# A change to a kernel

A Trainium2 kernel in Tile for eight cores. Each change is traced through the code before it is run; then its result is given, and at the end why.

## The inputs

From the reference program:

~~~python
kernel_name = 'mk_early_fusion_d1_tok_img1024_r4_bf4429'
~~~

The reference program's inputs, by name, type and shape, before any split over the cores:

~~~text
x: bfloat16 [64, 3, 96, 96]
txt: bfloat16 [64, 32, 256]
L0_tok_W: bfloat16 [768, 256]
L0_tok_b: bfloat16 [256]
L0_tok_class_token: bfloat16 [1, 1, 256]
L0_tok_pos_emb: bfloat16 [1, 37, 256]
L0_attn_W_Q: bfloat16 [256, 256]
L0_attn_W_K: bfloat16 [256, 256]
L0_attn_W_V: bfloat16 [256, 256]
L0_attn_W_O: bfloat16 [256, 256]
L0_ffn_w_gate: bfloat16 [8, 256]
L0_ffn_w_in: bfloat16 [8, 1024, 256]
L0_ffn_w_out: bfloat16 [8, 256, 1024]
~~~

## The kernel

This version passes the check below.

~~~python
import numpy as np
import ml_dtypes
from concourse import mybir, bass
from concourse.replica_groups import get_dma_mask_from_physical, logical_to_physical_core_id
from concourse.libnrt import PhysicalAddress
from concourse.bass import MemoryType
A = mybir.ActivationFunctionType
O = mybir.AluOpType
ET = mybir.EngineType
BF = mybir.dt.bfloat16
F32 = mybir.dt.float32
SH = ("core_a", "core_b", "hbm")
NTOK = 552
HT = 276
S = 69
QT_ = 138
TS = [128, 128, 128, 96, 72]
GR = [(0, 138), (138, 276), (276, 414), (414, 483), (483, 552)]
NT = len(TS)
TO = [sum(TS[:i]) for i in range(NT)]
NEG = -1e30
SAFE = 0.5
def input_shard_spec():
    return {
        "x": (SH, None, None, None),
        "txt": (SH, None, None),
        "L0_ffn_w_in": (SH, None, None),
        "L0_ffn_w_out": (SH, None, None),
    }
def _consts():
    bf = ml_dtypes.bfloat16
    cols = {}
    parts = []
    off = 0
    def put(name, arr):
        nonlocal off
        a = np.zeros((128, arr.shape[1]), np.float32)
        a[: arr.shape[0]] = arr
        cols[name] = (off, arr.shape[1])
        parts.append(a)
        off += arr.shape[1]
    eye = np.eye(128, dtype=np.float32)
    sel = np.zeros((39, 4, S), np.float32)
    for t in range(37):
        sel[t, :, t] = 1
    sel[37, :, 1:37] = 1
    sel[38, :, 0] = 1
    put("eye", eye)
    put("sel", sel.reshape(39, HT))
    hs = np.zeros((128, 8), np.float32)
    hs[np.arange(128), np.arange(128) // 16] = 1
    put("hsel", hs)
    put("hblk", hs @ hs.T)
    bm = np.zeros((80, 4, 4, S), np.float32)
    k = np.arange(S)[:, None]
    q = np.arange(S)[None, :]
    for rg in range(4):
        for sl in range(4):
            h = (sl // 2) * 8 + rg * 2 + sl % 2
            slope = 1.0 / 256.0 ** ((h + 1) / 16)
            bm[:S, rg, sl] = np.where(k <= q, slope * (k - q), NEG)
    bias = bm.reshape(80, 16 * S)
    decay = np.exp(bias)
    full = np.concatenate(parts, axis=1).astype(bf)
    msk = np.zeros((128, 2), np.float32)
    p = np.arange(128)
    msk[:, 0] = np.where((p // 16) % 2 == 0, 0.25, 0.0)
    msk[:, 1] = np.where((p // 16) % 2 == 1, 0.25, 0.0)
    return full, cols, bias.astype(bf), decay.astype(bf), msk
def kernel(tc, ins, outs):
    nc = tc.nc
    out = outs[0]
    cfull, ccol, cbias, cdecay, cmsk = _consts()
    ncol = cfull.shape[1]
    cdram = nc.inline_tensor(cfull, name="k_consts")
    mdram = nc.inline_tensor(cmsk, name="k_masks")
    bdram = nc.inline_tensor(cbias, name="k_bias")
    edram = nc.inline_tensor(cdecay, name="k_decay")
    groups = [list(range(8))]
    with (
        tc.sbuf_pool(name="sb", bufs=1) as sb,
        tc.sbuf_pool(name="wk", bufs=3) as wk,
        tc.sbuf_pool(name="slow", bufs=1) as slow,
        tc.tile_pool(name="scr", bufs=1, space=MemoryType.DRAM) as scr,
        tc.psum_pool(name="ps", bufs=1) as ps,
    ):
        def big():
            return ps.tile([128, 2, 512], F32, name="big", bufs=2)
        def mid(shape=(128, 512), dtype=F32):
            return ps.tile(list(shape), dtype, name="mid", bufs=4)
        xs = sb.tile([72, 2, 1536], BF, name="xs")
        wt = sb.tile([128, 6, 256], BF, name="wt")
        cst = sb.tile([128, ncol], BF, name="cst")
        dec = [sb.tile([80, n, 16 * S], BF, name=f"dec{n}") for n in (2, 6)]
        cen = sb.tile([128, 128], BF, name="cen")
        off = sb.tile([128, 128], BF, name="off")
        avg = sb.tile([128, 128], BF, name="avg")
        msk = sb.tile([128, 2], F32, name="msk")
        aug = sb.tile([39, 256], BF, name="aug")
        txt = sb.tile([128, 2, 256], BF, name="txt")
        wq = {n: sb.tile([128, 2, 256], BF, name=f"w{n}") for n in "QKVO"}
        wgn = sb.tile([8, 256], BF, name="wgn")
        win = sb.tile([128, 8, 256], BF, name="win")
        wout = sb.tile([128, 2, 1024], BF, name="wout")
        wall = sb.tile([128, 8, 512], BF, name="wall")
        every = [sb.tile([TS[i], 8, 256], BF, name=f"every{i}") for i in range(NT)]
        y = [sb.tile([TS[i], 256], BF, name=f"y{i}") for i in range(NT)]
        warm = sb.tile([128, 512], BF, name="warm")
        vb = sb.tile([S, 8, 16, 17], BF, name="vb")
        epsc = sb.tile([128, 1], F32, name="epsc")
        for half in range(2):
            nc.sync.dma_start(out=xs[:, half, :], in_=ins["x"][half * 4:half * 4 + 4].rearrange("b c (hp i) w -> (b c hp) (i w)", i=16))
        nc.scalar.dma_start(out=cst[:], in_=cdram[:, :])
        nc.scalar.dma_start(out=wt[:], in_=ins["L0_tok_W"].rearrange("(k p) e -> p k e", p=128))
        nc.scalar.preload_act_table_set("natural_log_exp_and_others")
        nc.scalar.dma_start(out=txt[:], in_=ins["txt"].rearrange("(g b) t e -> (b t) g e", g=2))
        nc.sync.dma_start(out=aug[0:37], in_=ins["L0_tok_pos_emb"][0])
        nc.sync.dma_start(out=aug[37:38], in_=ins["L0_tok_b"].rearrange("(o e) -> o e", o=1))
        nc.sync.dma_start(out=aug[38:39], in_=ins["L0_tok_class_token"][0])
        for n in "QKV":
            nc.sync.dma_start(out=wq[n][:], in_=ins[f"L0_attn_W_{n}"].rearrange("(c p) e -> p c e", p=128))
        nc.sync.dma_start(out=msk[:], in_=mdram[:, :])
        nc.sync.dma_start(out=wout[:], in_=ins["L0_ffn_w_out"][0].rearrange("(c p) h -> p c h", p=128))
        nc.sync.dma_start(out=win[:], in_=ins["L0_ffn_w_in"][0].rearrange("(c p) d -> p c d", p=128))
        nc.sync.dma_start(out=dec[0][:], in_=edram[:, :].unsqueeze(1).to_broadcast([80, 2, 16 * S]))
        nc.sync.dma_start(out=wq["O"][:], in_=ins["L0_attn_W_O"].rearrange("(c p) e -> p c e", p=128))
        nc.sync.dma_start(out=wgn[:], in_=ins["L0_ffn_w_gate"][:, :])
        nc.sync.dma_start(out=dec[1][:], in_=edram[:, :].unsqueeze(1).to_broadcast([80, 6, 16 * S]))
        nc.vector.memset(warm[:], 0.0)
        nc.vector.memset(epsc[:], 1e-5)
        ones8 = sb.tile([8, 1], BF, name="ones8")
        nc.vector.memset(ones8[:], 1.0)
        nc.vector.memset(off[:], -1.0 / 256)
        nc.vector.memset(avg[:], 1.0 / 256)
        nc.gpsimd.memset(vb[:, :, :, 16:17], 1.0)
        def C(name):
            o, n = ccol[name]
            return cst[:, o:o + n]
        eye = C("eye")
        wps = mid()
        def spin(n):
            for i in range(n):
                nc.tensor.matmul(wps[:, 0:128], lhsT=warm[:, 0:128], rhs=warm[:, 0:128], start=True, stop=True)
        spin(25)
        wT = {}
        def wtrans(n, eng):
            wT[n] = sb.tile([128, 2, 256], BF, name=f"wT{n}")
            tp = mid((128, 2, 256), BF)
            for k in range(2):
                for c in range(2):
                    nc.tensor.transpose(tp[:, k, c * 128:c * 128 + 128], wq[n][:, c, k * 128:k * 128 + 128], eye)
            (nc.scalar.copy if eng else nc.vector.tensor_copy)(wT[n][:], tp[:])
        hT = sb.tile([128, 2, NTOK], BF, name="hT")
        xT = sb.tile([128, 2, 2, 432], BF, name="xT")
        hps = [big(), big()]
        xp = sb.tile([72, 2, 6, 256], BF, name="xp")
        for bh in range(2):
            nc.vector.tensor_copy(
                xp[:, bh].rearrange("p w (i j) -> p w i j", j=16),
                xs[:, bh, :].rearrange("p (i w j) -> p w i j", i=16, j=16))
            for ih in range(2):
                tp = mid((128, 6, 72), BF)
                for wp in range(6):
                    nc.tensor.transpose(
                        tp[:, wp, :],
                        xp[:, bh, wp, ih * 128:ih * 128 + 128],
                        eye[0:72, 0:72])
                spin(5 if bh == 0 else 0)
                (nc.scalar.copy if ih else nc.vector.tensor_copy)(xT[:, bh, ih, :], tp[:].rearrange("p w c -> p (w c)"))
        nc.vector.tensor_tensor(out=cen[:], in0=eye, in1=off[:], op=O.add)
        for bh in range(2):
            for eh in range(2):
                es = slice(eh * 128, eh * 128 + 128)
                hv = hps[bh][:, eh, 0:HT].rearrange("p (b t) -> p b t", t=S)
                nc.tensor.matmul(hps[bh][:, eh, 0:HT], lhsT=aug[:, es], rhs=C("sel")[0:39], start=True, stop=False, skip_group_check=True)
                nc.tensor.matmul(
                    hv[:, :, 37:69],
                    lhsT=txt[:, bh, es], rhs=eye.rearrange("p (b t) -> p b t", t=32),
                    start=False, stop=False, skip_group_check=True)
                for ih in range(2):
                    for c in range(3):
                        nc.tensor.matmul(
                            hv[:, :, 1:37].rearrange("p b (h w) -> p w b h", w=6),
                            lhsT=wt[:, c * 2 + ih, es],
                            rhs=xT[:, bh, ih, :].rearrange("p (w b c h) -> p w b c h", w=6, b=4, c=3)[:, :, :, c, :],
                            start=False, stop=ih == 1 and c == 2, skip_group_check=True)
            nc.scalar.copy(out=hT[:, :, bh * HT:(bh + 1) * HT], in_=hps[bh][:, :, 0:HT])
            if bh == 0:
                for n in "QKV":
                    wtrans(n, n == "K")
        def layernorm(dst, lo, hi, lp, extra=None):
            sl = slice(lo, hi)
            n = hi - lo
            cps = lp[:, 0:2 * n].rearrange("p (m t) -> p m t", m=2)
            vps = lp[:, HT:HT + n]
            for m in range(2):
                for k in range(2):
                    nc.tensor.matmul(cps[:, m, :], lhsT=cen[:] if m == k else off[:], rhs=hT[:, k, sl], start=k == 0, stop=k == 1 and extra is None, skip_group_check=True)
                if extra is not None:
                    for k in range(2):
                        nc.tensor.matmul(cps[:, m, :], lhsT=extra[0][:, k, m * 128:m * 128 + 128], rhs=extra[1][:, k, sl], start=False, stop=k == 1, skip_group_check=True)
            sq = wk.tile([128, 2, QT_], BF, name="sq")
            nc.scalar.activation(out=sq[:, :, 0:n], in_=cps, func=A.Square)
            yield
            for k in range(2):
                nc.tensor.matmul(vps, lhsT=avg[:], rhs=sq[:, k, 0:n], start=k == 0, stop=k == 1, skip_group_check=True)
            lnv = wk.tile([128, QT_], F32, name="lnv")
            rst = wk.tile([128, QT_], F32, name="rst")
            nc.scalar.activation(out=lnv[:, 0:n], in_=vps, func=A.Ln, bias=epsc[:])
            nc.scalar.activation(out=rst[:, 0:n], in_=lnv[:, 0:n], func=A.Exp, scale=-0.5)
            nc.vector.tensor_tensor(out=dst[:, :, sl], in0=cps, in1=rst[:, 0:n].unsqueeze(1).to_broadcast([128, 2, n]), op=O.mult)
            yield
        xn = sb.tile([128, 2, NTOK], BF, name="xn")
        QT = sb.tile([128, 2, NTOK], BF, name="QT")
        KP = [sb.tile([128, 2, NTOK], BF, name=f"KP{i}") for i in range(2)]
        def qkv(q):
            sl = slice(q * QT_, (q + 1) * QT_)
            qk = []
            for n in "QK":
                p = mid((128, 2, QT_))
                qk.append(p)
                for m in range(2):
                    for k in range(2):
                        nc.tensor.matmul(p[:, m, :], lhsT=wT[n][:, k, m * 128:m * 128 + 128], rhs=xn[:, k, sl], start=k == 0, stop=k == 1, skip_group_check=True)
            nc.scalar.copy(out=QT[:, :, sl], in_=qk[0][:])
            for i in range(2):
                nc.vector.tensor_scalar(out=KP[i][:, :, sl], in0=qk[1][:], scalar1=msk[:, i:i + 1], scalar2=None, op0=O.mult)
            vps = mid((128, 2, 256))
            for i in range(2):
                b = q * 2 + i
                for k in range(2):
                    nc.tensor.matmul(vps[0:S, i, :], lhsT=xn[:, k, b * S:b * S + S], rhs=wT["V"][:, k, :], start=k == 0, stop=k == 1, skip_group_check=True)
            nc.scalar.copy(out=vb[:, q * 2:q * 2 + 2, :, 0:16], in_=vps[0:S].rearrange("p b (h d) -> p b h d", d=16))
        def decay(b):
            return dec[0][0:S, b, :] if b < 2 else dec[1][0:S, b - 2, :]
        def guard():
            gp = mid((128, 2, 2, 128))
            gm = sb.tile([128, 2, 2, 128], BF, name="gm")
            for j, n in enumerate("QK"):
                for m in range(2):
                    for k in range(2):
                        w = wT[n][:, k, m * 128:m * 128 + 128]
                        nc.tensor.matmul(gp[:, j, m, :], lhsT=w, rhs=w, start=k == 0, stop=k == 1, skip_group_check=True)
            nc.vector.tensor_tensor(out=gm[:].rearrange("p j m x -> p (j m) x"), in0=gp[:].rearrange("p j m x -> p (j m) x"), in1=C("hblk").unsqueeze(1).to_broadcast([128, 4, 128]), op=O.mult)
            yield
            pp = mid((128, 2, 2, 128))
            pm = sb.tile([128, 2, 2, 128], BF, name="pm")
            for j in range(2):
                for m in range(2):
                    nc.tensor.matmul(pp[:, j, m, :], lhsT=gm[:, j, m, :], rhs=gm[:, 1 - j, m, :], start=True, stop=True, skip_group_check=True)
            nc.scalar.copy(out=pm[:], in_=pp[:])
            yield
            p2 = mid((128, 2, 2, 128))
            ps2 = sb.tile([128, 2, 128], BF, name="ps2")
            pt2 = sb.tile([128, 2, 128], BF, name="pt2")
            for j in range(2):
                for m in range(2):
                    nc.tensor.matmul(p2[:, j, m, :], lhsT=pm[:, 1 - j, m, :], rhs=pm[:, j, m, :], start=True, stop=True, skip_group_check=True)
            nc.scalar.copy(out=ps2[:], in_=p2[:, 0])
            nc.vector.tensor_tensor(out=pt2[:], in0=p2[:, 1], in1=ps2[:], op=O.mult)
            yield
            tr = mid((128, 2, 128))
            for m in range(2):
                nc.tensor.matmul(tr[0:8, m, :], lhsT=C("hsel"), rhs=pt2[:, m, :], start=True, stop=True, skip_group_check=True)
            th = sb.tile([8, 2], F32, name="th")
            tb = sb.tile([8, 2], BF, name="tb")
            nc.vector.tensor_reduce(out=th[:], in_=tr[0:8], axis=mybir.AxisListType.X, op=O.add)
            nc.vector.tensor_scalar(out=tb[:], in0=th[:], scalar1=SAFE, scalar2=None, op0=O.is_le)
            yield
            cn = mid((128, 8))
            for m in range(2):
                nc.tensor.matmul(cn[0:1, 0:1], lhsT=tb[:, m:m + 1], rhs=ones8[:], start=m == 0, stop=m == 1, skip_group_check=True)
            nc.vector.tensor_copy(count[:], cn[0:1, 0:1])
            state.append(nc.gpsimd.value_load(count[:]))
            yield
        state = []
        count = sb.tile([1, 1], mybir.dt.int32, name="count")
        def rescue(q):
            sl = slice(q * QT_, (q + 1) * QT_)
            with tc.If(state[0] < 16):
                ks = slow.tile([128, 2, QT_], BF, name="ks")
                nc.gpsimd.tensor_tensor(out=ks[:], in0=KP[0][:, :, sl], in1=KP[1][:, :, sl], op=O.add)
                qd = scr.tile([256, QT_], BF, name="qd")
                kd = scr.tile([256, QT_], BF, name="kd")
                nc.gpsimd.dma_start(out=qd[:].rearrange("(c p) t -> p c t", p=128), in_=QT[:, :, sl])
                nc.gpsimd.dma_start(out=kd[:].rearrange("(c p) t -> p c t", p=128), in_=ks[:])
                md = scr.tile([1, 16 * S], F32, name="md")
                bq = slow.tile([80, 16 * S], BF, name="bq")
                base = slow.tile([S, 16], F32, name="base")
                nc.gpsimd.dma_start(out=bq[:], in_=bdram[:, :])
                nc.gpsimd.memset(base[:], float(np.e))
                for i in range(2):
                    qb = slow.tile([S, 16, 16, S], BF, name="qb")
                    kt = slow.tile([S, 16, 16], BF, name="kt")
                    s = slow.tile([S, 16, S], F32, name="s")
                    t = slow.tile([S, 16, S], F32, name="t")
                    mr = slow.tile([1, 16, S], F32, name="mr")
                    for c in range(2):
                        fs = slice(c * 128, c * 128 + 128)
                        for lo, hi in ((0, 64), (64, S)):
                            qsrc = qd[fs, i * S:i * S + S].rearrange("(o f) t -> o f t", o=1).to_broadcast([hi - lo, 128, S])
                            nc.gpsimd.dma_start(out=qb[lo:hi, c * 8:c * 8 + 8].rearrange("k h d t -> k (h d) t"), in_=qsrc)
                            nc.gpsimd.dma_start(out=kt[lo:hi, c * 8:c * 8 + 8].rearrange("k h d -> k (h d)").unsqueeze(2), in_=kd[fs, i * S + lo:i * S + hi].rearrange("f t -> t f").unsqueeze(2))
                    for d in range(16):
                        o = s if d == 0 else t
                        nc.gpsimd.tensor_tensor(out=o[:], in0=qb[:, :, d, :], in1=kt[:, :, d:d + 1].to_broadcast([S, 16, S]), op=O.mult)
                        if d:
                            nc.gpsimd.tensor_tensor(out=s[:], in0=s[:], in1=t[:], op=O.add)
                    bias = bq[0:S, :].rearrange("p (g c x) -> p c g x", g=4, c=2)
                    sv = s[:].rearrange("p (c g a) x -> p c g (a x)", c=2, g=4)
                    nc.gpsimd.tensor_tensor(out=sv, in0=sv, in1=bias, op=O.add)
                    nc.gpsimd.tensor_reduce(out=mr[:], in_=s[:], axis=mybir.AxisListType.C, op=O.max)
                    nc.gpsimd.dma_start(out=md[:], in_=mr[:].rearrange("p h x -> p (h x)"))
                    nc.gpsimd.dma_start(out=t[:].rearrange("p h x -> p (h x)"), in_=md[:].to_broadcast([S, 16 * S]))
                    nc.gpsimd.tensor_tensor(out=s[:], in0=s[:], in1=t[:], op=O.subtract)
                    nc.gpsimd.tensor_tensor(out=s[:], in0=base[:].unsqueeze(2).to_broadcast([S, 16, S]), in1=s[:], op=O.pow)
                    nc.gpsimd.tensor_copy(decay(2 * q + i).rearrange("p (g c x) -> p c g x", g=4, c=2), sv)
                nc.gpsimd.memset(QT[:, :, sl], 0.0)
        woT = sb.tile([128, 8, 256], BF, name="woT")
        we = sb.tile([128, 512], BF, name="we")
        def expert_transposes(c):
            tp = mid((128, 8, 128), BF)
            for h in range(8):
                nc.tensor.transpose(tp[:, h, :], wout[:, c, h * 128:h * 128 + 128], eye)
            (nc.scalar.copy if c else nc.vector.tensor_copy)(woT[:, :, c * 128:c * 128 + 128], tp[:])
        def expert_product():
            weps = mid((128, 2, 256))
            for m in range(2):
                for h in range(8):
                    nc.tensor.matmul(weps[:, m, :], lhsT=win[:, h, m * 128:m * 128 + 128], rhs=woT[:, h, :], start=h == 0, stop=h == 7, skip_group_check=True)
                    if h % 2:
                        yield
            nc.scalar.copy(out=we[:], in_=weps[:].rearrange("p m d -> p (m d)"))
            inc = cc.remote_dma_broadcast_einops(wall[:], we[:], remote_sem=cc.sems[0], repeat="R p f -> S p R f")
            cc.wait_inc(cc.sems[0], inc, acquire=[wall[:]])
        with tc.collective(replica_groups=groups, shared_outs=[wall[:]] + [e[:] for e in every], sems=1 + NT) as cc:
            def pre(q):
                yield from layernorm(xn, q * QT_, q * QT_ + QT_, mid())
                qkv(q)
                rescue(q)
                yield
            P = [pre(q) for q in range(4)]
            G = guard()
            next(P[0])
            next(G)
            next(P[1])
            next(P[0])
            next(G)
            next(P[2])
            next(P[1])
            next(G)
            next(G)
            next(G)
            next(P[0])
            next(P[3])
            next(P[2])
            next(P[1])
            expert_transposes(0)
            next(P[3])
            next(P[2])
            expert_transposes(1)
            wTO = sb.tile([128, 2, 256], BF, name="wTO")
            wCO = sb.tile([128, 2, 256], BF, name="wCO")
            tp = mid((128, 2, 256), BF)
            for k in range(2):
                for c in range(2):
                    nc.tensor.transpose(tp[:, k, c * 128:c * 128 + 128], wq["O"][:, c, k * 128:k * 128 + 128], eye)
            nc.vector.tensor_copy(wTO[:], tp[:])
            tp = mid((128, 2, 256))
            for k in range(2):
                for m in range(2):
                    for c in range(2):
                        nc.tensor.matmul(tp[:, k, m * 128:m * 128 + 128], lhsT=wq["O"][:, c, k * 128:k * 128 + 128], rhs=cen[:] if m == c else off[:], start=c == 0, stop=c == 1, skip_group_check=True)
            nc.scalar.copy(out=wCO[:], in_=tp[:])
            wgT = sb.tile([128, 2, 8], BF, name="wgT")
            tp = mid((128, 2, 8), BF)
            for k in range(2):
                nc.tensor.transpose(tp[:, k, :], wgn[:, k * 128:k * 128 + 128], eye[0:8, 0:8])
            nc.vector.tensor_copy(wgT[:], tp[:])
            OT = sb.tile([128, 2, NTOK], BF, name="OT")
            x2 = sb.tile([128, 2, NTOK], BF, name="x2")
            PTs = {}
            def scores(b):
                bs = slice(b * S, b * S + S)
                PT = PTs[b] = wk.tile([S, 4, 4, S], BF, name="PT")
                sps = [big(), big()]
                for slot in range(4):
                    ch, par = slot // 2, slot % 2
                    for rg in range(4):
                        r = rg * 32
                        nc.tensor.matmul(sps[rg // 2][0:S, rg % 2, slot * S:slot * S + S], lhsT=KP[par][r:r + 32, ch, bs], rhs=QT[r:r + 32, ch, bs], start=True, stop=True, skip_group_check=True)
                for rp in range(2):
                    pr = wk.tile([S, 2, HT], BF, name="praw")
                    nc.scalar.activation(out=pr[:], in_=sps[rp][0:S, :, 0:HT], func=A.Exp)
                    nc.vector.tensor_tensor(out=PT[:, rp * 2:rp * 2 + 2].rearrange("p a b q -> p (a b q)"), in0=pr[:].rearrange("p a x -> p (a x)"), in1=decay(b)[:, rp * 2 * HT:rp * 2 * HT + 2 * HT], op=O.mult)
            oks = {}
            def mix(b):
                PT = PTs.pop(b)
                ops = mid((128, 16, 17))
                for h in range(16):
                    ch, rg, par = h // 8, (h % 8) // 2, h % 2
                    nc.tensor.matmul(ops[0:S, h, :], lhsT=PT[:, rg, ch * 2 + par, :], rhs=vb[:, b, h, :], start=True, stop=True, skip_group_check=True)
                rcp = wk.tile([S, 16, 1], F32, name="rcp")
                ok = oks[b] = wk.tile([S, 16, 16], BF, name="ok")
                nc.vector.reciprocal(rcp[:], ops[0:S, :, 16:17])
                nc.vector.tensor_tensor(out=ok[:], in0=ops[0:S, :, 0:16], in1=rcp[:].to_broadcast([S, 16, 16]), op=O.mult)
            def turn(b):
                tp = mid((128, 2, 70), BF)
                okf = oks.pop(b)[:].rearrange("p h d -> p (h d)")
                for c in range(2):
                    nc.tensor.transpose(tp[:, c, 0:S], okf[:, c * 128:c * 128 + 128], eye[0:S, 0:S])
                nc.vector.tensor_copy(OT[:, :, b * S:b * S + S], tp[:, :, 0:S])
            fillers = []
            def fill(n):
                while n and fillers:
                    if next(fillers[0], 0) == 0:
                        fillers.pop(0)
                    else:
                        n -= 1
            def chain(t):
                n = TS[t]
                ts = slice(TO[t], TO[t] + n)
                lp = mid()
                yield from layernorm(x2, GR[t][0], GR[t][1], lp, (wCO, OT))
                lps = lp[:, 416:424]
                for k in range(2):
                    nc.tensor.matmul(lps[0:n], lhsT=x2[:, k, ts], rhs=wgT[:, k, :], start=k == 0, stop=k == 1, skip_group_check=True)
                m8 = wk.tile([128, 8], F32, name="m8")
                ng = wk.tile([128, 1], F32, name="ng")
                ex = wk.tile([128, 8], F32, name="ex")
                gu = wk.tile([128, 8], F32, name="gu")
                gs = wk.tile([128, 1], F32, name="gs")
                gr = wk.tile([128, 1], F32, name="gr")
                g = wk.tile([128, 8], BF, name="g")
                nc.vector.max(m8[0:n], lps[0:n])
                nc.vector.tensor_scalar(out=ng[0:n], in0=m8[0:n, 0:1], scalar1=-1.0, scalar2=None, op0=O.mult)
                nc.scalar.activation(out=ex[0:n], in_=lps[0:n], func=A.Exp, bias=ng[0:n])
                nc.vector.scalar_tensor_tensor(out=gu[0:n], in0=lps[0:n], scalar=m8[0:n, 1:2], in1=ex[0:n], op0=O.is_ge, op1=O.mult, accum_out=gs[0:n])
                nc.vector.reciprocal(gr[0:n], gs[0:n])
                nc.vector.tensor_scalar(out=g[0:n], in0=gu[0:n], scalar1=gr[0:n], scalar2=None, op0=O.mult)
                yield
                gb = wk.tile([128, 8, 128], BF, name="gb")
                xg = wk.tile([128, 8, 2, 128], BF, name="xg")
                for a in range(2):
                    es = slice(a * 4, a * 4 + 4)
                    gps = mid((128, 4, 128))
                    for e in range(4):
                        nc.tensor.matmul(gps[:, e, 0:n], lhsT=g[0:n, a * 4 + e:a * 4 + e + 1].to_broadcast([n, 128]), rhs=eye[0:n, 0:n], start=True, stop=True, skip_group_check=True)
                    nc.scalar.copy(out=gb[:, es, 0:n], in_=gps[:, :, 0:n])
                    nc.vector.tensor_tensor(
                        out=xg[:, es, :, 0:n],
                        in0=x2[:, :, ts].unsqueeze(1).to_broadcast([128, 4, 2, n]),
                        in1=gb[:, es, 0:n].unsqueeze(2).to_broadcast([128, 4, 2, n]), op=O.mult)
                fillers.append(expert(t, xg))
                yield
            def expert(t, xg):
                n = TS[t]
                ts = slice(TO[t], TO[t] + n)
                yps = mid((128, 256))
                for k in range(2):
                    nc.tensor.matmul(yps[0:n, :], lhsT=OT[:, k, ts], rhs=wTO[:, k, :], start=k == 0, stop=False, skip_group_check=True)
                for k in range(2):
                    nc.tensor.matmul(yps[0:n, k * 128:k * 128 + 128], lhsT=hT[:, k, ts], rhs=eye, start=False, stop=False, skip_group_check=True)
                yield
                for e in range(8):
                    for k in range(2):
                        nc.tensor.matmul(yps[0:n, :], lhsT=xg[:, e, k, 0:n], rhs=wall[:, e, k * 256:k * 256 + 256], start=False, stop=e == 7 and k == 1, skip_group_check=True)
                    if e < 7:
                        yield
                nc.scalar.copy(out=y[t][:], in_=yps[0:n, :])
                yield
            active = []
            def step():
                for p in list(active):
                    if next(p, 0) == 0:
                        active.remove(p)
            fillers.append(expert_product())
            start = {3: 0, 5: 1, 7: 2, 8: 3, 9: 4}
            later = {0: (3,)}
            for b in range(10):
                if b < 8:
                    scores(b)
                fill(2)
                if b >= 2:
                    turn(b - 2)
                if b in start:
                    active.append(chain(start[b]))
                step()
                for q in later.get(b, ())[0:1]:
                    next(P[q])
                fill(2)
                if 1 <= b < 9:
                    mix(b - 1)
                step()
                for q in later.get(b, ())[1:2]:
                    next(P[q])
            while active:
                fill(5)
                step()
            fill(100)
            of = out.rearrange("b t e -> (b t) e").rearrange("(r n) e -> n r e", r=8)
            for arm in tc.SwitchCoreId([ET.Pool, ET.SP]):
                rank = arm.logical % 8
                if rank == 0:
                    srcs = [logical_to_physical_core_id(arm.logical + r, arm.node_id_4, trn_type="TRN2") for r in range(1, 8)]
                    tot = sum(bin(get_dma_mask_from_physical(s, arm.pa.phys)).count("1") for s in srcs)
                    for t in range(NT):
                        cc.wait_inc(cc.sems[1 + t], tot, acquire=[every[t][:]])
                        nc.sync.dma_start(out=of[TO[t]:TO[t] + TS[t], 0, :], in_=y[t][:])
                        nc.sync.dma_start(out=of[TO[t]:TO[t] + TS[t], 1:8, :], in_=every[t][:, 1:8, :])
                else:
                    dst = logical_to_physical_core_id(arm.logical - rank, arm.node_id_4, trn_type="TRN2")
                    pa = PhysicalAddress.from_phys(dst, node_id=arm.node_id_4)
                    mask = get_dma_mask_from_physical(arm.pa.phys, dst)
                    for t in range(NT):
                        cc.remote_dma(every[t][:, rank, :], y[t][:], remote_sem=cc.sems[1 + t], pid=pa.pnc, routing_id=pa.rid, dma_engine_mask=mask)
~~~

## The check

Each version is built for the chip and then run in the instruction-level simulator with its race detector on. The run must end, and the outputs must be finite and agree with the reference within bounds. A version can fail by a data race, a semaphore race, a deadlock, NaN or inf, wrong values, a read of memory that it has not written, or a refusal by the build. The simulator fills memory that was never written with NaN and refuses most reads of bytes that still belong to an earlier tile. Tile gives a tile its slot at its first write; tiles of one tag take their slots in the order in which the code first writes them, while other ready work may be reordered; a deadlock over slots is found when the kernel is built.

## Change 1, to the kernel above

~~~diff
--- before.py
+++ after.py
@@ -40,13 +40,13 @@
         parts.append(a)
         off += arr.shape[1]
     eye = np.eye(128, dtype=np.float32)
-    sel = np.zeros((39, 4, S), np.float32)
+    sel = np.zeros((39, 2, S), np.float32)
     for t in range(37):
         sel[t, :, t] = 1
     sel[37, :, 1:37] = 1
     sel[38, :, 0] = 1
     put("eye", eye)
-    put("sel", sel.reshape(39, HT))
+    put("sel", sel.reshape(39, QT_))
     hs = np.zeros((128, 8), np.float32)
     hs[np.arange(128), np.arange(128) // 16] = 1
     put("hsel", hs)
@@ -85,9 +85,9 @@
         tc.psum_pool(name="ps", bufs=1) as ps,
     ):
         def big():
-            return ps.tile([128, 2, 512], F32, name="big", bufs=2)
+            return ps.tile([128, 2, 512], F32, name="big", bufs=1)
         def mid(shape=(128, 512), dtype=F32):
-            return ps.tile(list(shape), dtype, name="mid", bufs=4)
+            return ps.tile(list(shape), dtype, name="mid", bufs=6)
         xs = sb.tile([72, 2, 1536], BF, name="xs")
         wt = sb.tile([128, 6, 256], BF, name="wt")
         cst = sb.tile([128, ncol], BF, name="cst")
@@ -152,7 +152,6 @@
             (nc.scalar.copy if eng else nc.vector.tensor_copy)(wT[n][:], tp[:])
         hT = sb.tile([128, 2, NTOK], BF, name="hT")
         xT = sb.tile([128, 2, 2, 432], BF, name="xT")
-        hps = [big(), big()]
         xp = sb.tile([72, 2, 6, 256], BF, name="xp")
         for bh in range(2):
             nc.vector.tensor_copy(
@@ -168,26 +167,26 @@
                 spin(5 if bh == 0 else 0)
                 (nc.scalar.copy if ih else nc.vector.tensor_copy)(xT[:, bh, ih, :], tp[:].rearrange("p w c -> p (w c)"))
         nc.vector.tensor_tensor(out=cen[:], in0=eye, in1=off[:], op=O.add)
-        for bh in range(2):
+        def embed(q):
+            bh, qq = q // 2, q % 2
+            hp = mid((128, 2, QT_))
+            rows = slice(qq * 64, qq * 64 + 64)
             for eh in range(2):
                 es = slice(eh * 128, eh * 128 + 128)
-                hv = hps[bh][:, eh, 0:HT].rearrange("p (b t) -> p b t", t=S)
-                nc.tensor.matmul(hps[bh][:, eh, 0:HT], lhsT=aug[:, es], rhs=C("sel")[0:39], start=True, stop=False, skip_group_check=True)
+                hv = hp[:, eh, :].rearrange("p (b t) -> p b t", t=S)
+                nc.tensor.matmul(hp[:, eh, :], lhsT=aug[:, es], rhs=C("sel")[0:39, 0:QT_], start=True, stop=False, skip_group_check=True)
                 nc.tensor.matmul(
                     hv[:, :, 37:69],
-                    lhsT=txt[:, bh, es], rhs=eye.rearrange("p (b t) -> p b t", t=32),
+                    lhsT=txt[rows, bh, es], rhs=eye[rows, rows].rearrange("p (b t) -> p b t", t=32),
                     start=False, stop=False, skip_group_check=True)
                 for ih in range(2):
                     for c in range(3):
                         nc.tensor.matmul(
                             hv[:, :, 1:37].rearrange("p b (h w) -> p w b h", w=6),
                             lhsT=wt[:, c * 2 + ih, es],
-                            rhs=xT[:, bh, ih, :].rearrange("p (w b c h) -> p w b c h", w=6, b=4, c=3)[:, :, :, c, :],
+                            rhs=xT[:, bh, ih, :].rearrange("p (w b c h) -> p w b c h", w=6, b=4, c=3)[:, :, qq * 2:qq * 2 + 2, c, :],
                             start=False, stop=ih == 1 and c == 2, skip_group_check=True)
-            nc.scalar.copy(out=hT[:, :, bh * HT:(bh + 1) * HT], in_=hps[bh][:, :, 0:HT])
-            if bh == 0:
-                for n in "QKV":
-                    wtrans(n, n == "K")
+            nc.scalar.copy(out=hT[:, :, q * QT_:(q + 1) * QT_], in_=hp[:])
         def layernorm(dst, lo, hi, lp, extra=None):
             sl = slice(lo, hi)
             n = hi - lo
@@ -337,28 +336,39 @@
             def pre(q):
                 yield from layernorm(xn, q * QT_, q * QT_ + QT_, mid())
                 qkv(q)
-                rescue(q)
                 yield
             P = [pre(q) for q in range(4)]
             G = guard()
+            embed(0)
+            wtrans("Q", 0)
+            embed(1)
+            next(P[0])
+            wtrans("K", 1)
+            next(P[1])
+            embed(2)
             next(P[0])
             next(G)
+            wtrans("V", 0)
+            embed(3)
+            next(P[2])
             next(P[1])
             next(P[0])
             next(G)
+            next(P[3])
             next(P[2])
             next(P[1])
             next(G)
-            next(G)
-            next(G)
-            next(P[0])
-            next(P[3])
-            next(P[2])
-            next(P[1])
             expert_transposes(0)
             next(P[3])
             next(P[2])
+            next(G)
+            next(G)
+            rescue(0)
+            rescue(1)
             expert_transposes(1)
+            next(P[3])
+            rescue(2)
+            rescue(3)
             wTO = sb.tile([128, 2, 256], BF, name="wTO")
             wCO = sb.tile([128, 2, 256], BF, name="wCO")
             tp = mid((128, 2, 256), BF)
@@ -383,15 +393,17 @@
             def scores(b):
                 bs = slice(b * S, b * S + S)
                 PT = PTs[b] = wk.tile([S, 4, 4, S], BF, name="PT")
-                sps = [big(), big()]
-                for slot in range(4):
-                    ch, par = slot // 2, slot % 2
-                    for rg in range(4):
-                        r = rg * 32
-                        nc.tensor.matmul(sps[rg // 2][0:S, rg % 2, slot * S:slot * S + S], lhsT=KP[par][r:r + 32, ch, bs], rhs=QT[r:r + 32, ch, bs], start=True, stop=True, skip_group_check=True)
                 for rp in range(2):
+                    sps = big()
+                    for slot in range(4):
+                        ch, par = slot // 2, slot % 2
+                        for i in range(2):
+                            r = (rp * 2 + i) * 32
+                            nc.tensor.matmul(sps[0:S, i, slot * S:slot * S + S], lhsT=KP[par][r:r + 32, ch, bs], rhs=QT[r:r + 32, ch, bs], start=True, stop=True, skip_group_check=True)
                     pr = wk.tile([S, 2, HT], BF, name="praw")
-                    nc.scalar.activation(out=pr[:], in_=sps[rp][0:S, :, 0:HT], func=A.Exp)
+                    nc.scalar.activation(out=pr[:], in_=sps[0:S, :, 0:HT], func=A.Exp)
+                    if rp == 0:
+                        yield
                     nc.vector.tensor_tensor(out=PT[:, rp * 2:rp * 2 + 2].rearrange("p a b q -> p (a b q)"), in0=pr[:].rearrange("p a x -> p (a x)"), in1=decay(b)[:, rp * 2 * HT:rp * 2 * HT + 2 * HT], op=O.mult)
             oks = {}
             def mix(b):
@@ -476,26 +488,28 @@
                         active.remove(p)
             fillers.append(expert_product())
             start = {3: 0, 5: 1, 7: 2, 8: 3, 9: 4}
-            later = {0: (3,)}
             for b in range(10):
-                if b < 8:
-                    scores(b)
-                fill(2)
                 if b >= 2:
                     turn(b - 2)
                 if b in start:
                     active.append(chain(start[b]))
                 step()
-                for q in later.get(b, ())[0:1]:
-                    next(P[q])
-                fill(2)
+                fill(1)
+                if b < 8:
+                    sc = scores(b)
+                    next(sc)
+                step()
+                fill(1)
                 if 1 <= b < 9:
                     mix(b - 1)
                 step()
-                for q in later.get(b, ())[1:2]:
-                    next(P[q])
+                fill(1)
+                if b < 8:
+                    next(sc, 0)
+                step()
+                fill(1)
             while active:
-                fill(5)
+                fill(3)
                 step()
             fill(100)
             of = out.rearrange("b t e -> (b t) e").rearrange("(r n) e -> n r e", r=8)
~~~

### Trace

1. The diff, hunk by hunk.
- `sel` narrows from (39, 4, S) to (39, 2, S), so the constant has `QT_` = 138 columns.
- Tag `big` goes from 2 buffers to 1, and tag `mid` from 4 to 6.
- `hps` goes. The embedding becomes `embed(q)` on one `mid` tile (128, 2, 138), with `txt` and `eye` cut to 64 partitions by `rows`.
- `rescue(q)` leaves `pre`. The prologue interleaves `embed`, `wtrans`, P and G, then calls the four rescues.
- `scores` becomes a generator with one `big` tile per `rp`.
- The main loop has four `step`/`fill(1)` pairs per b, `later` goes, and the tail uses `fill(3)`.

2. PSUM space. A `big` tile is 2·512·4 = 4096 bytes, or two banks. One `big` and six one-bank `mid` tiles make 2 + 6 = 8 banks, exactly the 8 that exist. The new `hp` is 2·138·4 = 1104 bytes, within one bank. Space closes.

3. Constants and shapes in `embed`. `sel.reshape(39, QT_)` is 39·2·69, and `C("sel")[0:39, 0:QT_]` reads all 138 columns. `hv[:, :, 37:69]` is 2×32 columns, and `eye[rows, rows]` viewed with t=32 is also 2×32. `txt` holds (b t) on partitions with four b, so qq=1 takes b 2 and 3 on partitions 64..127. For the image, `qq * 2:qq * 2 + 2` gives 6×2×6, which matches the output view. The values are right.

4. Does the second `start=True` in the bank lose anything? For eh=0 the bits are cleared, `sel` writes columns 0..137, and the text and image matmuls add. For eh=1, columns 138..275, `start=True` clears the bits of the whole bank again, but eh=0 is complete and its data stays. The copy then reads 2×138 columns, all written. Closed.

5. Which rows of the array do these matmuls use? For q=0 and q=2, `aug` takes partitions 0..38 and the text takes 0..63: overlapping rows from start 0. For q=1 and q=3, `rows` is 64..127. The sequence on bank `hp`, eh=0, is:
- `lhsT=aug[:, es]`, K=39, rows from 0, columns 0..137;
- `lhsT=txt[rows, bh, es]`, K=64, rows from 64, columns 37..68 of each b;
- six image matmuls, K=128.

The first fits the 64-row tile at 0, and the second is the 64-row tile at 64. Both write all 128 output partitions of one bank. In the old code the text matmul had K=128 and shared rows with the `aug` matmul, so this pair is new.

6. Does anything order that pair? Both are on TensorE, and Tile gives two instructions of that engine queue order only. The Trainium skill's PSUM page says that different row tiles may not access one bank at the same time, and that software must separate them. It reports that two TensorE writes from different row tiles of one tiling mode into one bank and quadrant raise a collision, or give silently wrong sums at 1 or 2 columns. Here the writes are 138 and 64 columns. The TensorE page's in-order start and finish still lets row tiles overlap, with starts about 4 ns apart. No instruction on another engine stands between the two, so no semaphore wait separates them. The suspicion stays open, for eh=0 and eh=1 of q=1 and q=3.

7. The same test on `scores`. For rp=0, i=0 and 1 use rows 0 and 32 and write banks 0 and 1 of `sps`. For rp=1, rows 64 and 96 write banks 0 and 1. Within one tile each row group has its own bank. Between rp=0 and rp=1, the only `big` slot is released by the `A.Exp` read, which waits for the rp=0 matmuls. Between b and b+1 the same release holds. This one closes.

8. Prologue order. P[0] first runs after `embed(0)`, P[1] after `embed(1)`, P[2] after `embed(3)` (hence after `embed(2)`), and P[3] after `embed(3)`. `guard` starts after `wtrans("Q", 0)` and `wtrans("K", 1)`. The first `qkv`, the third `next(P[0])`, comes after `wtrans("V", 0)`. G gets five nexts before `rescue(0)`, and its fifth segment appends to `state`, so `state[0]` exists. P[3] gets its third next before `rescue(3)`. Every `hT`, `xn`, `QT` and `KP` slice has its writer first.

9. The generator in `scores`. At b=3, `next(sc)` makes the rp=0 scores and their Exp. `mix(2)` pops `PTs[2]`, complete since the previous trip. `next(sc, 0)` then multiplies into both halves of `PT`. At b=8 only `mix(7)` runs. `praw` and `PT` have three slots each and at most two are live. Closed.

10. Slots in the main loop. A chain has four segments and each trip has four steps, so chain 0 ends in b=3, chain 1 in b=5 and chain 4 in b=9. `lp` is live for one chain, with one `yps` or `weps` and the passing tiles of `turn`, `mix` and `gps`: under six. For `xg` with three slots, expert 0 gets 1 fill in b=3, 4 in b=4 and 4 in b=5, which is its nine. Expert 1 finishes in b=8, before chain 4 writes the fifth `xg` in b=9. No cycle.

11. Data order in the chains. Chain 0 at b=3 follows `turn(1)`, chain 1 follows `turn(3)` and chain 4 at b=9 follows `turn(7)`. The experts queue behind `expert_product`, whose `wait_inc` on `cc.sems[0]` precedes reads of `wall`. The semaphores are untouched.

12. Weighing. Shapes, values, slots and semaphores hold. The open place is the odd `embed`: rows 0..63, then rows 64..127, write one bank back to back with only queue order between them. By the chip's rule that is a bank conflict on TensorE, so a race report is the first failure expected. The remaining doubt is whether the check treats a K=39 and a K=64 matmul as concurrent row tiles.

Verdict before the run: it fails with a data race (chance of passing: 42 in 100).

### Result

The version failed with a data race.

~~~text
concourse.bass_interp.WorkerRaceCondition: Worker process crashed during simulation: 1 (exit code 1), 2 (exit code 1), 3 (exit code 1), 4 (exit code 1), 5 (exit code 1), 6 (exit code 1), 7 (exit code 1), 8 (exit code 1)
Worker 1 raised bass_rust.PsumBankConflict: PSUM bank conflict (core 0): PE WRITE(mid_275) and the earlier PE WRITE(mid_275) both use PSUM bank 0, partitions 0-31, and nothing orders them: the earlier instruction is PE instruction #160 and engine PE is only synchronized with PE instructions through #94. PSUM collision: two Tensor Engine matmuls from different row tiles (stationary operands at SBUF partitions 0 and 64, tiling mode 64x128) write the same PSUM bank quadrant (partitions 0-127 and 0-127) without ordering. The PE array runs different row tiles of one tiling mode concurrently; on trn [cut]
Prior Instruction I-276 :  PE Matmult wait:S[PE_88]>=47 out=[dt.float32@mid_275_set:[[276, 128], [1, 138]]] in=[dt.bfloat16@cst_110_set+128:[[402, 39], [1, 138]], dt.bfloat16@aug_117_set:[[256, 39], [1, 128]]] start_tensor_calc=True stop_tensor_calc=False tile_size=(64, 128) tile_position=(0, 0) ldweights=False  layer=timed_kernel
Current Instruction I-277 :  PE Matmult out=[dt.float32@mid_275_set+37:[[276, 128], [69, 2], [1, 32]]] in=[dt.bfloat16@cst_110_set+25792:[[402, 64], [1, 64]], dt.bfloat16@txt_118_set+32768:[[512, 64], [1, 128]]] start_tensor_calc=False stop_tensor_calc=False tile_size=(64, 128) tile_position=(64, 0) ldweights=False  layer=timed_kernel
Prior Instruction Traceback:
File "kernel.py", line 344, in kernel
embed(1)
File "kernel.py", line 177, in embed
nc.tensor.matmul(hp[:, eh, :], lhsT=aug[:, es], rhs=C("sel")[0:39, 0:QT_], start=True, stop=False, skip_group_check=True)
~~~

## Trying a fix

Steps 5 and 6 found this: #160 is the `aug` matmul of `embed(1)` at tile position (0, 0), and I-277 is the `txt[rows, bh, es]` matmul at (64, 0), both into `mid_275`, bank 0. The text product must span all 128 rows.

~~~diff
--- before.py
+++ after.py
@@ -178,5 +178,5 @@
                 nc.tensor.matmul(
                     hv[:, :, 37:69],
-                    lhsT=txt[rows, bh, es], rhs=eye[rows, rows].rearrange("p (b t) -> p b t", t=32),
+                    lhsT=txt[:, bh, es], rhs=eye[:, rows].rearrange("p (b t) -> p b t", t=32),
                     start=False, stop=False, skip_group_check=True)
                 for ih in range(2):
~~~

With K=128 the text matmul again shares rows with `aug`, as in the passing kernel. `eye[:, rows]` still selects the same 64 text rows; the others add finite values times zero, and the shapes remain 2x32. No tile or slot changes. The `scores` row groups keep separate banks, with `A.Exp` between the pairs. The remaining risk is a fault in the reordered prologue or main loop that this early stop hid. Chance of passing: 85 in 100.

The patched version passed the check.

The patched version passed, so no second fault showed, but it was not run on a chip. The patch cures the fault: one edit serves both `embed(1)` and `embed(3)`, with no wait added. It gives up only the 64-partition text operand. "The text product must span all 128 rows" is too strong: a separate bank for each row tile's product would also remove the conflict.

## Why change 1 failed

The deciding rule is in the Trainium skill's PSUM page: different row tiles of one tiling mode may not write the same bank quadrant unordered, and queue order does not separate them. The kernel before the change was protected by the K=128 text operand with the full `eye`. A chip would be harmed: the page measured error 1004 for such writes at four or more columns per matmul.

The trace in hindsight. The trace's verdict was right. Step 6 decided it, on the pair found in step 5, and the run settles step 12's doubt whether K=39 and K=64 count as concurrent row tiles. `embed(3)` was not reached in the failing run.

Step 10's counts hold. Expert 0 takes its ninth yield from the last `fill(1)` of b=5, and chain 1 queues expert 1 in that trip's last `step()`. Expert 1 then gets four yields in b=6, four in b=7 and its ninth from the first `fill(1)` of b=8, before chain 4 writes `xg` in b=9. The pass of the patched version agrees with steps 7 to 11, which found no other fault.

To carry over. When a matmul that writes a PSUM bank is cut to part of the contraction partitions, check the start partition and K of its neighbours writing that bank: different row tiles of one tiling mode that write the same bank and quadrant need an ordering that TensorE queue order does not give, or separate banks, or operands that share rows.
